# A change to a kernel

A Trainium2 kernel in Tile for eight cores. Each change is traced through the code before it is run; then its result is given, and at the end why.

## The inputs

From the reference program:

~~~python
kernel_name = 'mk_seq_postln_d1_jaxref_r8_65ff3b'
~~~

The reference program's inputs, by name, type and shape, before any split over the cores:

~~~text
L0_attn_hidden_states: bfloat16 [2, 1024, 128]
L0_attn_Wq: bfloat16 [128, 128]
L0_attn_bq: bfloat16 [128]
L0_attn_Wk: bfloat16 [128, 128]
L0_attn_bk: bfloat16 [128]
L0_attn_Wv: bfloat16 [128, 128]
L0_attn_bv: bfloat16 [128]
L0_ffn_ln1_g: bfloat16 [128]
L0_ffn_ln1_b: bfloat16 [128]
L0_ffn_ln2_g: bfloat16 [128]
L0_ffn_ln2_b: bfloat16 [128]
L0_ffn_wq: bfloat16 [128, 128]
L0_ffn_bq: bfloat16 [128]
L0_ffn_wk: bfloat16 [128, 128]
L0_ffn_bk: bfloat16 [128]
L0_ffn_wv: bfloat16 [128, 128]
L0_ffn_bv: bfloat16 [128]
L0_ffn_wo: bfloat16 [128, 128]
L0_ffn_bo: bfloat16 [128]
L0_ffn_gate_w: bfloat16 [128, 8]
L0_ffn_gate_b: bfloat16 [8]
L0_ffn_w1: bfloat16 [8, 128, 512]
L0_ffn_b1: bfloat16 [8, 512]
L0_ffn_w2: bfloat16 [8, 512, 128]
L0_ffn_b2: bfloat16 [8, 128]
~~~

## The kernel

This version passes the check below. Parts that the changes do not touch are left out, as marked.

~~~python
import contextlib
import math
import concourse.bass as bass
from concourse import mybir
BF = mybir.dt.bfloat16
F16 = mybir.dt.float16
F32 = mybir.dt.float32
I32 = mybir.dt.int32
U32 = mybir.dt.uint32
ACT = mybir.ActivationFunctionType
OP = mybir.AluOpType
AX = mybir.AxisListType
ENG = mybir.EngineType
EPS = 1e-5
SCALE = 1.0 / math.sqrt(8.0)
SHIFT2 = 50.0
FW = (130, 128)
ROWS, COVER = 2, 2
ACT_E = ((5, 6, 7), (1, 2, 4, 6, 7))
SUM_LO, SUM_HI = 1e-26, 1e30
GOOD = 8.0 * 128 * 64
def input_shard_spec():
    return {"L0_attn_hidden_states": ("core_a", None, None)}
def redo_with_row_max(tc, ins, out, w, j4, b4):
    nc = tc.nc
    ident, colb, xg = w["ident"], w["colb"], w["xg"]
    with (
        tc.sbuf_pool(name="r_const", bufs=1) as cp,
        tc.sbuf_pool(name="r_work", bufs=2) as wp,
        tc.psum_pool(name="r_S", bufs=1) as psS,
        tc.psum_pool(name="r_T", bufs=1) as psT,
        tc.psum_pool(name="r_M", bufs=2) as psM,
    ):
        f32 = lambda shape, name: cp.tile(shape, F32, name="r_" + name)
        tmp = lambda shape, name: wp.tile(shape, F32, tag=name, name="r_" + name)
        mm = lambda: psM.tile([128, 512], F32, tag="m", name="r_m")
        every = f32([128, 8, 256], "every")
        mine = f32([128, 256], "mine")
        fin_all = cp.tile([128, 8, 256], BF, name="r_finall")
        fin = cp.tile([128, 256], BF, name="r_fin")
        idf = f32([128, 128], "idf")
        nc.vector.tensor_copy(idf[:], ident[:])
# ... lines 43 to 69 left out
        nc.vector.tensor_tensor(out=dist[:], in0=dist[:], in1=dist[:], op=OP.mult)
        nc.vector.tensor_scalar(dist[:], dist[:], 1.5, None, op0=OP.is_gt)
        nc.vector.tensor_tensor(out=dist[:], in0=dist[:], in1=row[:], op=OP.mult)
        nc.vector.tensor_tensor(out=dist[:], in0=dist[:], in1=key[:], op=OP.mult)
        nc.vector.tensor_scalar(dist[:], dist[:], 0.5, -1e30, op0=OP.is_gt, op1=OP.mult)
        WT = cp.tile([128, 3, 128], BF, name="r_WT")
        XT = cp.tile([128, 1024], BF, name="r_XT")
        KT, V, Qm = f32([128, 1024], "KT"), f32([128, 8, 128], "V"), f32([128, 2, 16, 128], "Qm")
        pt = psT.tile([128, 2048], BF, tag="t", name="r_t")
# ... lines 79 to 83 left out
        pt = psT.tile([128, 2048], BF, tag="t", name="r_t")
# ... lines 85 to 87 left out
        def queries(t, wq, bias, src):
            p = mm()
            nc.tensor.matmul(p[:, 0:128], wq, src, start=True, stop=True)
            q = tmp([128, 128], "q")
            nc.vector.tensor_scalar(q[:], p[:, 0:128], bias, None, op0=OP.add)
            for h in range(16):
                nc.vector.tensor_scalar(Qm[:, t, h, :], q[:], hm[:, h : h + 1], None, op0=OP.mult)
        def attend(t, mask):
            o = tmp([128, 128], "o")
            for h in range(16):
                s = psS.tile([128, 1024], F32, tag="s", name="r_s")
# ... lines 99 to 101 left out
                sm = tmp([128, 1024], "sm")
                if mask is None:
                    nc.vector.tensor_scalar(sm[:], s[:], SCALE, None, op0=OP.mult)
                else:
                    nc.vector.tensor_scalar(sm[:], s[:], SCALE, None, op0=OP.mult)
                    nc.vector.tensor_tensor(
                        out=sm[:].rearrange("p (b k) -> p b k", k=64), in0=sm[:].rearrange("p (b k) -> p b k", k=64),
                        in1=mask.unsqueeze(2).broadcast_to([128, 16, 64]), op=OP.add,
                    )
                mx = tmp([128, 1], "mx")
                nc.vector.tensor_reduce(out=mx[:], in_=sm[:], op=OP.max, axis=AX.X)
                nc.vector.tensor_scalar(mx[:], mx[:], -1.0, None, op0=OP.mult)
                p = tmp([128, 1024], "p")
                total = tmp([128, 1], "total")
                nc.scalar.activation(p[:], sm[:], ACT.Exp, bias=mx[:])
                nc.vector.tensor_reduce(out=total[:], in_=p[:], op=OP.add, axis=AX.X)
                ptr = psT.tile([128, 1024], F32, tag="t", name="r_tf")
# ... lines 119 to 129 left out
                nc.vector.reciprocal(rec[:], total[:])
                nc.vector.tensor_scalar(o[:, h * 8 : h * 8 + 8], po[:, 0:8], rec[:], None, op0=OP.mult)
            return o
        def normalise(dst, y):
            st, mv, rs = tmp([128, 6], "st"), tmp([128, 2], "mv"), tmp([128, 1], "rs")
            nc.vector.bn_stats(st[:], y)
            nc.vector.bn_aggr(mv[:], st[:])
            nc.scalar.activation(rs[:], mv[:, 1:2], ACT.Ln, bias=eps[:])
            nc.scalar.activation(rs[:], rs[:], ACT.Exp, scale=-0.5)
            nc.vector.tensor_scalar(dst, y, mv[:, 0:1], rs[:], op0=OP.subtract, op1=OP.mult)
        def transposed(src):
            p = mm()
            nc.tensor.transpose(p[:, 0:128], src, idf[:])
            return p
        res = cp.tile([128, 2, 128], BF, name="r_res")
# ... lines 145 to 147 left out
        nc.vector.tensor_tensor(
            out=y[:], in0=res[:], in1=w["bvb"][:].unsqueeze(1).broadcast_to([128, 2, 128]), op=OP.add
        )
        x1 = f32([128, 2, 128], "x1")
# ... lines 152 to 154 left out
        for i in range(2):
            p = mm()
            sl = slice(i * 512, i * 512 + 512)
            nc.tensor.matmul(p[:], WT[:, 1, :], XT[:, sl], start=True, stop=True)
            nc.vector.tensor_scalar(KT[:, sl], p[:], vcol(1), None, op0=OP.add)
        for c in range(8):
            p = mm()
# ... lines 162 to 175 left out
        with tc.collective(
            replica_groups=[list(range(8))], shared_outs=[every[:], fin_all[:]], sems=2
        ) as cc:
            inc = cc.remote_dma_broadcast_einops(every[:], mine[:], remote_sem=cc.sems[0], repeat="R p f -> S p R f")
# ... lines 180 to 184 left out
            for i in range(2):
                p = mm()
                sl = slice(i * 512, i * 512 + 512)
                nc.tensor.matmul(p[:], wf[:, 1, :], keys[:, sl], start=True, stop=True)
                nc.vector.tensor_scalar(KT[:, sl], p[:], vcol(5), None, op0=OP.add)
            for c in range(8):
                p = mm()
                nc.tensor.matmul(p[:, 0:128], keys[:, c * 128 : c * 128 + 128], wf[:, 2, :], start=True, stop=True)
                nc.vector.tensor_copy(V[:, c, :], p[:, 0:128])
            bvc = f32([128, 128], "bvc")
            nc.vector.tensor_copy(bvc[:], vec[:, 8:9].broadcast_to([128, 128]))
            bo2 = f32([128, 128], "bo2")
            p = mm()
            nc.tensor.matmul(p[:, 0:128], bvc[:], wf[:, 3, :], start=True, stop=True)
            nc.vector.tensor_tensor(out=bo2[:], in0=p[:, 0:128], in1=w["bob"][:], op=OP.add)
            vtf, B1C, b2f = f32([32, 128], "vtf"), f32([128, 32], "B1C"), f32([8, 128], "b2f")
# ... lines 201 to 205 left out
            for t in range(2):
                o = attend(t, None)
                p = transposed(o[:])
                oT = tmp([128, 128], "oT")
# ... lines 210 to 223 left out
                ix = wp.tile([128, 8], U32, tag="ix", name="r_ix")
# ... lines 225 to 227 left out
                nc.vector.tensor_tensor(
                    out=oh[:], in0=w["iota"][:], in1=ix[:, 0:1].broadcast_to([128, 8]), op=OP.is_equal
                )
                p = transposed_rows = mm()
# ... lines 232 to 266 left out
def kernel(tc, ins, outs):
    out = outs[0]
    with tc.sbuf_pool(name="const", bufs=1) as cp:
        flag, kept = main_pass(tc, ins, out, cp)
        with tc.If(flag):
            redo_with_row_max(tc, ins, out, kept, kept["j4"], kept["b4"])
def main_pass(tc, ins, out, cp):
    nc = tc.nc
    A = lambda n: ins["L0_attn_" + n]
    Fn = lambda n: ins["L0_ffn_" + n]
    x2 = A("hidden_states")[0, :, :]
    AD = F16
# ... lines 279 to 284 left out
    ):
        spool = contextlib.ExitStack()
        psS = spool.enter_context(tc.psum_pool(name="psS", bufs=2))
        every = [cp.tile([128, 8, 128], AD, name=f"every{t}") for t in range(2)]
        fin_all = [cp.tile([128, 8, FW[t]], BF, name=f"fin{t}") for t in range(2)]
        mine = [cp.tile([128, 128], AD, name=f"mine{t}") for t in range(2)]
        fin = [cp.tile([128, FW[t]], BF, name=f"fmine{t}") for t in range(2)]
        xg = cp.tile([128, 8, 128], BF, name="xg")
        xsrc = x2.rearrange("(p c) f -> p c f", c=8)
        wqkv = cp.tile([128, 3, 128], BF, name="wqkv")
        colb = cp.tile([128, 9], BF, name="colb")
        col = lambda i, ap: nc.sync.dma_start(out=colb[:, i : i + 1], in_=ap[:].unsqueeze(1))
        ident = cp.tile([128, 128], BF, name="ident")
# ... lines 298 to 308 left out
        hm = cp.tile([128, 16], AD, name="hm")
# ... lines 310 to 319 left out
        warm = cp.tile([128, 512], BF, name="warm")
        nc.vector.memset(warm[:], 0.0)
        pid = nc.partition_id()
        pw = psS.tile([128, 1024], F32, tag="S", name="pw")
        def keep_pe(k, tile=pw, n=512):
            for _ in range(k):
                nc.tensor.matmul(tile[:, 0:n], warm[:, 0:128], warm[:, 0:n], start=True, stop=True)
        keep_pe(2)
        j4 = pid % 4
        b4 = (pid // 4) * 4
        xb = cp.tile([128, 2, 128], BF, name="xb")
        nc.sync.dma_start(out=xb[:, 0, :], in_=x2[bass.ds(j4 * 192 + 128, 128), :])
        bvb = cp.tile([128, 128], BF, name="bvb")
        nc.sync.dma_start(out=bvb[:], in_=A("bv")[:].unsqueeze(0).broadcast_to([128, 128]))
        nc.sync.dma_start(out=xb[0:64, 1, :], in_=x2[bass.ds(j4 * 192 + 256, 64), :])
        for g, base in enumerate((0, 960, 64, 896)):
# ... lines 336 to 342 left out
        w2x = cp.tile([128, 4, 128], BF, name="w2x")
# ... lines 344 to 350 left out
        bob = cp.tile([128, 128], BF, name="bob")
        nc.sync.dma_start(out=bob[:], in_=Fn("bo")[:].unsqueeze(0).broadcast_to([128, 128]))
        col(6, Fn("ln2_g"))
        col(7, Fn("ln2_b"))
        gw = cp.tile([128, 8], BF, name="gw")
        nc.sync.dma_start(out=gw[:], in_=Fn("gate_w")[:, :])
        gb = cp.tile([128, 8], BF, name="gb")
        nc.sync.dma_start(out=gb[:], in_=Fn("gate_b")[:].unsqueeze(0).broadcast_to([128, 8]))
        b2s = cp.tile([8, 128], BF, name="b2s")
        nc.sync.dma_start(out=b2s[:], in_=Fn("b2")[:, :])
        vt = cp.tile([32, 128], BF, name="vt")
        nc.sync.dma_start(out=vt[:], in_=Fn("b1").rearrange("e (c f) -> (e c) f", f=128))
        w1s = cp.tile([128, 8, 512], BF, name="w1s")
        w2s = cp.tile([128, 32, 128], BF, name="w2s")
        def load_experts():
            nc.vector.tensor_copy(w1s[:, 0, 0:1], mine[1][:, 0:1])
            nc.sync.dma_start(out=w1s[:], in_=Fn("w1").rearrange("e h f -> h e f"))
        def load_experts2():
            nc.vector.tensor_copy(w2s[:, 0, 0:1], every[0][:, 0, 0:1])
            nc.sync.dma_start(out=w2s[:], in_=Fn("w2").rearrange("e (c f) h -> f (e c) h", f=128))
        V1 = cp.tile([128, 11, 16, 9], BF, name="V1")
        V2 = cp.tile([128, 8, 16, 9], BF, name="V2")
# ... lines 373 to 375 left out
        hm4 = cp.tile([128, 4], F32, name="hm4")
        bqm = cp.tile([128, 4], F32, name="bqm")
        HM4 = cp.tile([128, 4, 128], AD, name="HM4")
        nc.vector.tensor_reduce(out=hm4[:], in_=hm[:].rearrange("p (r a) -> p a r", a=4), op=OP.add, axis=AX.X)
        nc.vector.tensor_copy(HM4[:], hm4[:].unsqueeze(2).broadcast_to([128, 4, 128]))
        VEC = cp.tile([128, 9], F32, name="VEC")
        nc.gpsimd.tensor_copy(VEC[:, 0:1], colb[:, 0:1])
        nc.gpsimd.tensor_tensor(out=bqm[:], in0=hm4[:], in1=colb[:, 0:1].broadcast_to([128, 4]), op=OP.mult)
        HM = cp.tile([128, 16, 128], AD, name="HM")
        for h in (8, 12, 0, 4):
            nc.gpsimd.tensor_copy(HM[:, h : h + 4, :], hm[:, h : h + 4].unsqueeze(2).broadcast_to([128, 4, 128]))
        bq1, _, g1, b1l, bq2, _, g2, b2l, _ = [VEC[:, i : i + 1] for i in range(9)]
        ones = cp.tile([128, 1], BF, name="ones")
        nc.gpsimd.memset(ones[:], 1.0)
        nc.gpsimd.memset(fin[0][:, 128:130], 0.0)
        iota = cp.tile([128, 8], U32, name="iota")
        nc.gpsimd.iota(iota[:], pattern=[[1, 8]], base=0, channel_multiplier=0)
        ident16 = cp.tile([128, 128], AD, name="ident16")
        nc.gpsimd.tensor_copy(ident16[:], ident[:])
        identf = cp.tile([128, 128], F32, name="identf")
        nc.gpsimd.tensor_copy(identf[:], ident[:])
        mhalf = cp.tile([128, 1], F32, name="mhalf")
        nc.gpsimd.memset(mhalf[:], -0.5)
        epst = cp.tile([128, 1], F32, name="epst")
        nc.gpsimd.memset(epst[:], EPS)
        WT = cp.tile([128, 3, 128], BF, name="WT")
        XT = cp.tile([128, 1088], BF, name="XT")
        KT = cp.tile([128, 1088], AD, name="KT")
        KC = cp.tile([128, 128], AD, name="KC")
        Qs = cp.tile([128, 256], AD, name="Qs")
        KW = cp.tile([128, 320], AD, name="KW")
        Qm4 = cp.tile([128, 4, 128], AD, name="Qm4")
        Qm = cp.tile([128, 2, 16, 128], AD, name="Qm")
        blk = lambda T: T[:, 64:1088].rearrange("p (b k) -> p b k", k=64)
        XTv = XT[:, 64:1088].rearrange("k (p c) -> k c p", c=8)
        pts = [
            psO.tile([128, 1024], BF, tag="O", name="pt0"),
            psO.tile([128, 1024], BF, tag="O", name="pt1"),
            psS.tile([128, 2048], BF, tag="S", name="pt2"),
            psM.tile([128, 1024], BF, tag="m", name="pt3"),
        ]
        ptw = psM.tile([128, 1024], BF, tag="m", name="ptw")
        def xtr(c):
            off = c % 2 * 128
            nc.tensor.transpose(pts[c // 2][:, off : off + 128], xg[:, c, :], ident[:])
        def unpack(g):
            copy = (nc.vector.tensor_copy, nc.scalar.copy)[g % 2]
            copy(XTv[:, 2 * g : 2 * g + 2, :], pts[g][:, 0:256].rearrange("k (c p) -> k c p", p=128))
        def wtr(i, tile, off):
            nc.tensor.transpose(tile[:, off : off + 128], wqkv[:, i, :], ident[:])
# ... lines 426 to 439 left out
        def mask_heads(dst, q, h0, h1):
            nc.vector.tensor_tensor(
                out=dst[:, h0:h1, :], in0=q.unsqueeze(1).broadcast_to([128, h1 - h0, 128]), in1=HM[:, h0:h1, :],
                op=OP.mult,
            )
        pkc = psM.tile([128, 512], F32, tag="m", name="pkc")
# ... lines 446 to 448 left out
        pqa = psO.tile([128, 512], F32, tag="O", name="pqa")
        nc.tensor.matmul(pqa[:, 0:128], WT[:, 0, :], qwin(128), start=True, stop=True)
        pq = psM.tile([128, 512], F32, tag="m", name="pq")
        nc.tensor.matmul(pq[:, 0:192], WT[:, 0, :], qwin(192), start=True, stop=True)
        pkw = psO.tile([128, 512], F32, tag="O", name="pkw")
# ... lines 454 to 460 left out
        nc.vector.scalar_tensor_tensor(
            out=Qm4[:, 2:4, :], in0=pq[:, 0:128].unsqueeze(1).broadcast_to([128, 2, 128]), scalar=bq1,
            in1=HM4[:, 2:4, :], op0=OP.add, op1=OP.mult,
        )
        nc.scalar.copy(KW[:], pkw[:, 0:320])
        nc.vector.tensor_scalar(Qs[:, 0:192], pq[:, 0:192], bq1, None, op0=OP.add)
        ptv = psM.tile([128, 1024], BF, tag="m", name="ptwv")
        nc.tensor.transpose(ptv[:, 0:128], wqkv[:, 2, :], ident[:])
# ... lines 469 to 471 left out
        def kfull(i):
            pk = psM.tile([128, 512], F32, tag="m", name="pkf")
            nc.tensor.matmul(pk[:], WT[:, 1, :], XT[:, 64 + i * 512 : i * 512 + 576], start=True, stop=True)
            nc.vector.tensor_copy(KT[:, 64 + i * 512 : i * 512 + 576], pk[:])
        r4 = lambda ap: ap.rearrange("p (c h d) -> p c h d", h=16, d=8)
        win = lambda T, blk0: T[:, bass.ds(j4 * 192 + 128 + 64 * blk0, 128)]
        def key_cols(T, c):
            if c < 8:
                return T[:, c * 128 : c * 128 + 128]
            return win(T, {8: 0, 9: 2, 10: 3}[c])
        def vproj(chunks, s0, pool, tag):
            n = len(chunks)
            pv = pool.tile([128, 512], F32, tag=tag, name="pv")
            for i, c in enumerate(chunks):
                nc.tensor.matmul(pv[:, i * 128 : i * 128 + 128], key_cols(XT, c), WT[:, 2, :], start=True, stop=True)
            return pv
        def vA():
            pv = vproj([0, 8, 9], 0, psM, "m")
            nc.vector.tensor_copy(V1[:, 0, :, 0:8], pv[:, 0:128].rearrange("p (h d) -> p h d", d=8))
            nc.vector.tensor_copy(V1[:, 8:10, :, 0:8], r4(pv[:, 128:384]))
        def qB():
            pq = psM.tile([128, 512], F32, tag="m", name="pqg")
            for i, (lo, hi, st) in enumerate(((0, 16, 15), (1, 15, 13))):
                nc.tensor.matmul(
                    pq[:, i * 32 : i * 32 + 32], WT[:, 0, :],
                    blk(XT).rearrange("k b (p c) -> k b p c", c=4)[:, lo:hi:st, :, bass.ds(j4, 1)], start=True, stop=True,
                )
            nc.vector.tensor_scalar(Qs[:, 192:256], pq[:, 0:64], bq1, None, op0=OP.add)
            mask_heads(Qm[:, 1], Qs[:, 128:256], 0, 8)
            mask_heads(Qm[:, 1], Qs[:, 128:256], 8, 16)
        def vB(chunks):
            pv = vproj(chunks, 0, psM, "m")
            if chunks[-1] == 10:
                nc.vector.tensor_copy(V1[64:128, 10, :, 0:8], pv[64:128, 384:512].rearrange("p (h d) -> p h d", d=8))
                chunks = chunks[:-1]
            n = len(chunks)
            nc.vector.tensor_copy(V1[:, chunks[0] : chunks[0] + n, :, 0:8], r4(pv[:, 0 : n * 128]))
        xbv = cp.tile([128, 2, 128], F32, name="xbv")
        def resid():
            nc.gpsimd.tensor_tensor(
                out=xbv[:], in0=xb[:], in1=bvb[:].unsqueeze(1).broadcast_to([128, 2, 128]), op=OP.add
            )
        def vecs():
            nc.gpsimd.tensor_copy(VEC[:, 1:9], colb[:, 1:9])
        chk = cp.tile([128, 4, 16], F32, name="chk")
        def safe_count():
            cl = wp.tile([128, 4, 16], F32, tag="cl", name="cl")
            nc.gpsimd.tensor_scalar(cl[:], chk[:], SUM_LO, SUM_HI, op0=OP.max, op1=OP.min)
            nc.vector.tensor_tensor(out=cl[:], in0=cl[:], in1=chk[:], op=OP.is_equal)
            with nc.allow_low_precision("a count up to 64"):
                nc.vector.tensor_reduce(out=fin[0][:, 128:129], in_=cl[:], op=OP.add, axis=AX.XY)
        def all_safe():
            pc = psM.tile([128, 512], F32, tag="m", name="pc")
            nc.tensor.matmul(pc[0:1, 0:8], ones[:], fin_all[0][:, :, 128], start=True, stop=True)
            tot = cp.tile([1, 1], F32, name="tot")
            nc.vector.tensor_reduce(out=tot[:], in_=pc[0:1, 0:8], op=OP.add, axis=AX.X)
            bad = cp.tile([1, 1], I32, name="bad")
            nc.vector.tensor_scalar(bad[:], tot[:], GOOD, None, op0=OP.not_equal)
            return nc.values_load(bad[:], min_val=0, max_val=1, skip_runtime_bounds_check_because="a comparison result")
        with tc.collective(
            replica_groups=[list(range(8))],
            shared_outs=[every[0][:], every[1][:], fin_all[0][:], fin_all[1][:]],
            sems=4,
        ) as cc:
            class Job:
                def __init__(self, pair, KQ, O, V, shift, fix, tot, sset):
                    self.pair, self.KQ, self.O, self.V = pair, KQ, O, V
                    self.shift, self.fix, self.tot, self.sset = shift, fix, tot, sset
                def S(self):
                    self.s = psS.tile([128, 1024], F32, tag="S", name="S")
                    self.pieces, calls = [], []
                    for k, unit in enumerate(self.pair):
                        off = 512 * k
                        for i, (vc, q0, nq, hs) in enumerate(unit):
                            n = len(hs) * nq
                            calls.append((i, k, vc, q0, nq, hs, off, n))
                            self.pieces.append((off, nq, vc, q0, hs))
                            off += n
                        self.width = off
                    for (i, k, vc, q0, nq, hs, off, n) in sorted(calls):
                        nc.tensor.matmul(
                            self.s[:, off : off + n], *self.KQ(vc, hs, q0, nq), start=True, stop=True,
                        )
                def E(self):
                    self.p = pp.tile([128, 1024], BF, tag="P", name="P")
                    w = self.width
                    nc.scalar.activation(self.p[:, 0:w], self.s[:, 0:w], ACT.Exp, bias=self.shift, scale=SCALE)
                def F(self):
                    return any([self.fix(self.p, off, nq, vc, hs) for (off, nq, vc, q0, hs) in self.pieces])
                def PV(self):
                    O, sset = self.O(), self.sset
                    for (off, nq, vc, q0, hs) in self.pieces:
                        if len(hs) == 16:
                            assert sset
                            for r in range(4):
                                nc.tensor.matmul(
                                    O[:, 16 + 4 * r : 20 + 4 * r, :], self.p[:, off + r * 128 : off + r * 128 + 128],
                                    V1[:, vc, 4 * r : 4 * r + 4, :], start=False, stop=(vc == 6), skip_group_check=True,
                                )
                            continue
                        for a, h in enumerate(hs):
                            n = sset.get(h, 0) + nq
                            first = not sset
                            sset[h] = n
                            nc.tensor.matmul(
                                O[q0 : q0 + nq, h, :], self.p[:, off + a * nq : off + (a + 1) * nq], self.V(vc, h),
                                start=first, stop=(n == self.tot), skip_group_check=True,
                            )
            def s1_jobs(t):
                u = []
                hsr = [list(range(4 * r, 4 * r + 4)) for r in range(4)]
                if t == 0:
                    for c in (0, 8, 9):
                        u += [[(c, 0, 128, hs)] for hs in hsr]
                    u = u[0:2] + u[4:12] + u[2:4]
                else:
                    u += [[(0, 0, 128, hs)] for hs in hsr]
                    u += [[(c, 64, 32, list(range(16)))] for c in (2, 3, 4, 5, 6)]
                    near = [[(9, 0, 64, hs), (10, 0, 64, hs)] for hs in hsr]
                    w = [[(1, 64, 48, hs), (7, 64, 64, hs)] for hs in hsr]
                    u += [w[0], near[0], w[1], near[1], w[2], near[2], w[3], near[3]]
                return [u[i : i + 2] for i in range(0, len(u), 2)]
            def fixA(P, off, nq, vc, hs):
                v = P[:, off : off + 512].rearrange("p (h q) -> p h q", h=4)
                if vc == 8:
                    nc.gpsimd.memset(v[0:64, :, 64:128], 0.0)
                elif vc == 9:
                    nc.gpsimd.memset(v[64:128, :, 0:64], 0.0)
                return vc >= 8
            def fixB(P, off, nq, vc, hs):
                if vc == 7:
                    v = P[:, off : off + 256].rearrange("p (h q) -> p h q", h=4)
                    nc.gpsimd.memset(v[:, :, 32:48], 0.0)
                return vc == 7
            nofix = lambda *a: False
            def rstd(var, name, scale=None, act=False):
                rs = wp.tile([128, 1], F32, tag="rs" + name, name="rs")
                if act:
                    nc.scalar.activation(rs[:], var, ACT.Ln, bias=epst[:])
                    nc.scalar.activation(rs[:], rs[:], ACT.Exp, scale=-0.5)
                    return rs
                ve = wp.tile([128, 1], F32, tag="ve" + name, name="ve")
                if scale is None:
                    nc.vector.tensor_scalar(ve[:], var, EPS, None, op0=OP.add)
                else:
                    nc.vector.tensor_scalar(ve[:], var, scale, EPS * EPS, op0=OP.mult, op1=OP.add)
                nc.gpsimd.tensor_tensor(out=rs[:], in0=ve[:], in1=mhalf[:], op=OP.pow)
                return rs
            def stats(y):
                st = wp.tile([128, 6], F32, tag="st", name="st")
                nc.vector.bn_stats(st[:], y)
                mv = wp.tile([128, 2], F32, tag="mv", name="mv")
                nc.vector.bn_aggr(mv[:], st[:])
                return mv[:, 0:1], mv[:, 1:2]
            def normed(O, k, dst):
                rec = wp.tile([128, 16], F32, tag="rec", name="rec")
                nc.vector.reciprocal(rec[:], O[:, 0:16, 8])
                nc.vector.tensor_tensor(
                    out=dst.rearrange("p (h d) -> p h d", d=8), in0=O[:, 0:16, 0:8],
                    in1=rec[:].unsqueeze(2).broadcast_to([128, 16, 8]), op=OP.mult,
                )
                nc.vector.tensor_copy(chk[:, k, :], O[:, 0:16, 8])
            og = cp.tile([128, 16, 9], F32, name="og")
            def take_diag():
                nc.vector.tensor_copy(og[:], OT["1", 1][:, 16:32, :])
            def add_diag():
                for a in range(4):
                    nc.tensor.matmul(
                        OT["1", 1][64:96, a:16:4, :], identf[:, 32 * a : 32 * a + 32],
                        og[:].rearrange("p (r a) d -> p r a d", a=4)[:, :, a, :], start=False, stop=False,
                        skip_group_check=True,
                    )
            x1 = cp.tile([128, 2, 128], F32, name="x1")
            Q2m = cp.tile([128, 2, 16, 128], AD, name="Q2m")
            K2T = cp.tile([128, 2, 512], AD, name="K2T")
            class Fin1:
                def __init__(self, t):
                    self.t = t
                def a(self, O):
                    t = self.t
                    self.y = y = wp.tile([128, 128], F32, tag="y", name="y")
                    normed(O, t, y[:])
                    nc.vector.tensor_tensor(out=y[:], in0=y[:], in1=xbv[:, t, :], op=OP.add)
                    self.m, self.v = stats(y[:])
                    rs = rstd(self.v, "a", 1.0 + EPS)
                    self.z = wp.tile([128, 128], AD, tag="z", name="z")
                    nc.vector.tensor_scalar(self.z[:], y[:], self.m, rs[:], op0=OP.subtract, op1=OP.mult)
                def b(self):
                    t = self.t
                    pz = psM.tile([128, 1024], AD, tag="m", name="pz")
                    nc.tensor.transpose(pz[:, 0:128], self.z[:], ident16[:])
                    nc.vector.tensor_scalar(mine[t][:], pz[:, 0:128], g1, b1l, op0=OP.mult, op1=OP.add)
                    inc = cc.remote_dma_broadcast_einops(
                        every[t][:], mine[t][:], remote_sem=cc.sems[t], repeat="R p f -> S p R f"
                    )
                    cc.wait_inc(cc.sems[t], inc, acquire=[every[t][:]])
                def c(self):
                    t = self.t
                    pq = psM.tile([128, 512], F32, tag="m", name="pq2")
                    nc.tensor.matmul(pq[:, 0:128], w2x[:, 0, :], mine[t][:], start=True, stop=True)
                    q2 = wp.tile([128, 128], AD, tag="q2", name="q2")
                    nc.vector.tensor_scalar(q2[:], pq[:, 0:128], bq2, None, op0=OP.add)
                    mask_heads(Q2m[:, t], q2[:], 0, 8)
                    mask_heads(Q2m[:, t], q2[:], 8, 16)
                def x1a(self):
                    self.rs1 = rstd(self.v, "b")
                def x1b(self):
                    nc.vector.tensor_scalar(
                        x1[:, self.t, :], self.y[:], self.m, self.rs1[:], op0=OP.subtract, op1=OP.mult
                    )
                def d(self):
                    t = self.t
                    pk = psM.tile([128, 512], F32, tag="m", name="pk3")
                    nc.tensor.matmul(pk[:], w2x[:, 1, :], every[t][:, bass.ds(b4, 4), :], start=True, stop=True)
                    nc.vector.tensor_copy(K2T[:, t, 0:128], pk[:, 0:128])
                    nc.vector.tensor_copy(K2T[:, t, 128:512], pk[:, 128:512])
                def e(self):
                    t = self.t
                    pv = psM.tile([128, 512], F32, tag="m", name="pv3")
                    for s in range(4):
                        nc.tensor.matmul(
                            pv[:, s * 128 : s * 128 + 128], every[t][:, bass.ds(b4 + s, 1), :], w2x[:, 2, :],
                            start=True, stop=True,
                        )
                    nc.vector.tensor_copy(V2[:, 4 * t : 4 * t + 4, :, 0:8], r4(pv[:]))
            bo2 = cp.tile([128, 128], F32, name="bo2")
            bvc = cp.tile([128, 128], BF, name="bvc")
            B1C = cp.tile([128, 32], F32, name="B1C")
            NB1 = cp.tile([128, 32], F32, name="NB1")
            B1b = cp.tile([128, 32], BF, name="B1b")
            bw = cp.tile([128, 8], AD, name="bw")
            b2f = [cp.tile([128, 128], AD, name=f"b2f{t}") for t in range(2)]
            esel = cp.tile([128, 8, 128], AD, name="esel")
            dvsel = [cp.tile([8, 1], F32, name=f"dvsel{t}") for t in range(2)]
            def expert_consts():
                for t in range(2):
                    nc.gpsimd.memset(b2f[t][:], 0.0)
                nc.gpsimd.tensor_copy(esel[:], ident16[:, 0:8].unsqueeze(2).broadcast_to([128, 8, 128]))
                for t in range(2):
                    nc.gpsimd.memset(dvsel[t][:], 1.0)
                    for e in ACT_E[t]:
                        nc.gpsimd.affine_select(
                            out=dvsel[t][:], in_=dvsel[t][:], compare_op=OP.not_equal, fill=0.0, base=-e,
                            pattern=[[0, 1]], channel_multiplier=1,
                        )
            def biases():
                pb = psM.tile([128, 512], F32, tag="m", name="pb")
                nc.gpsimd.tensor_copy(bvc[:], VEC[:, 8:9].broadcast_to([128, 128]))
                nc.tensor.matmul(pb[:, 0:128], bvc[:], w2x[:, 3, :], start=True, stop=True)
                nc.vector.tensor_tensor(out=bo2[:], in0=pb[:, 0:128], in1=bob[:], op=OP.add)
                pt = psM.tile([128, 1024], BF, tag="m", name="ptv")
                nc.tensor.transpose(pt[:, 0:32], vt[:], ident[0:32, 0:32])
                nc.vector.tensor_copy(B1C[:], pt[:, 0:32])
                nc.vector.tensor_scalar(NB1[:], B1C[:], -1.0, None, op0=OP.mult)
                nc.vector.tensor_copy(B1b[:], pt[:, 0:32])
            fold = {}
            def fold1(e):
                if e == 0:
                    fold["p"] = psM.tile([128, 512], F32, tag="m", name="pf")
                pf = fold["p"]
                for c in range(4):
                    i = e * 4 + c
                    nc.tensor.matmul(
                        pf[:, e : e + 1], w2s[:, i, :], B1b[:, i : i + 1], start=(c == 0), stop=(c == 3),
                    )
                if e == 7:
                    nc.vector.tensor_copy(bw[:], pf[:, 0:8])
            def fold2():
                pt = psM.tile([128, 1024], AD, tag="m", name="ptf")
                nc.tensor.transpose(pt[0:8, 0:128], bw[:], ident16[:])
                for t in range(2):
                    nc.vector.scalar_tensor_tensor(
                        out=b2f[t][0:8, :], in0=pt[0:8, 0:128], scalar=dvsel[t][:], in1=b2s[:], op0=OP.mult, op1=OP.add
                    )
            late = [None]
            class Tail:
                def __init__(self, t, exposed):
                    self.t, self.exposed = t, exposed
                    self.mids, self.pms, self.pys = {}, {}, {}
                def a(self, O):
                    t = self.t
                    self.on = wp.tile([128, 128], AD, tag="on", name="on")
                    normed(O, 2 + t, self.on[:])
                def pre(self):
                    self.x1b = wp.tile([128, 128], F32, tag="x1b", name="x1b")
                    nc.gpsimd.tensor_tensor(out=self.x1b[:], in0=x1[:, self.t, :], in1=bo2[:], op=OP.add)
                def b(self):
                    pz = psM.tile([128, 1024], AD, tag="m", name="pzo")
                    nc.tensor.transpose(pz[:, 0:128], self.on[:], ident16[:])
                    self.onT = wp.tile([128, 128], AD, tag="onT", name="onT")
                    nc.vector.tensor_copy(self.onT[:], pz[:, 0:128])
                def c(self):
                    po = psM.tile([128, 512], F32, tag="m", name="po")
                    nc.tensor.matmul(po[:, 0:128], self.onT[:], w2x[:, 3, :], start=True, stop=True)
                    self.x2t = wp.tile([128, 128], F32, tag="x2t", name="x2t")
                    nc.vector.tensor_tensor(out=self.x2t[:], in0=po[:, 0:128], in1=self.x1b[:], op=OP.add)
                    self.m, v = stats(self.x2t[:])
                    self.rs = rstd(v, "c", act=self.exposed)
                def c2(self):
                    m, rs = self.m, self.rs
                    self.z = wp.tile([128, 128], AD, tag="z2", name="z2")
                    nc.vector.tensor_scalar(self.z[:], self.x2t[:], m, rs[:], op0=OP.subtract, op1=OP.mult)
                    self.acc0 = wp.tile([128, 128], F32, tag="acc0", name="acc0")
                    nc.gpsimd.tensor_tensor(out=self.acc0[:], in0=self.x2t[:], in1=x1[:, self.t, :], op=OP.add)
                def d(self):
                    pz = psM.tile([128, 1024], AD, tag="m", name="pz2")
                    nc.tensor.transpose(pz[:, 0:128], self.z[:], ident16[:])
                    self.pz = pz
                    if not self.exposed:
                        self.d2()
                def d2(self):
                    self.h2 = wp.tile([128, 128], AD, tag="h2", name="h2")
                    nc.vector.tensor_scalar(self.h2[:], self.pz[:, 0:128], g2, b2l, op0=OP.mult, op1=OP.add)
                def gate(self):
                    pg = psM.tile([128, 512], F32, tag="m", name="pg")
                    nc.tensor.matmul(pg[:, 0:8], self.h2[:], gw[:], start=True, stop=True)
                    self.lgt = wp.tile([128, 8], F32, tag="lgt", name="lgt")
                    nc.vector.tensor_tensor(out=self.lgt[:], in0=pg[:, 0:8], in1=gb[:], op=OP.add)
                def ga(self):
                    self.mx = wp.tile([128, 8], F32, tag="mx", name="mx")
                    nc.vector.max(self.mx[:], self.lgt[:])
                def gb(self):
                    self.ix = wp.tile([128, 8], U32, tag="ix", name="ix")
                    nc.vector.max_index(self.ix[:], self.mx[:], self.lgt[:])
                def gc(self):
                    self.oh = wp.tile([128, 8], F32, tag="oh", name="oh")
                    nc.vector.tensor_tensor(
                        out=self.oh[:], in0=iota[:], in1=self.ix[:, 0:1].broadcast_to([128, 8]), op=OP.is_equal
                    )
                def ohb_(self):
                    self.ohb = wp.tile([128, 8], AD, tag="ohb", name="ohb")
                    nc.vector.tensor_copy(self.ohb[:], self.oh[:])
                def w1(self, e):
                    if late[0]:
                        pm = late[0].tile([128, 512], F32, tag="t", name="pmt")
                    else:
                        pm = psM.tile([128, 512], F32, tag="m", name="pm")
                    for f in range(4):
                        nc.tensor.matmul(
                            pm[:, f * 128 : f * 128 + 128], w1s[:, e, f * 128 : f * 128 + 128], self.h2[:],
                            start=True, stop=True,
                        )
                    self.pms[e] = pm
                def relu(self, e):
                    pm = self.pms[e]
                    mid = wp.tile([128, 512], AD, tag="mid", name="mid", bufs=4)
# ... lines 818 to 821 left out
                    else:
                        nc.vector.tensor_tensor(
                            out=mid[:].rearrange("p (c q) -> p c q", c=4),
                            in0=pm[:].rearrange("p (c q) -> p c q", c=4),
                            in1=NB1[:, e * 4 : e * 4 + 4].unsqueeze(2).broadcast_to([128, 4, 128]), op=OP.max,
                        )
                    self.mids[e] = mid
                def wr(self, e):
                    self.w1(e)
                    self.relu(e)
                def gate2(self):
                    pz = psM.tile([128, 1024], AD, tag="m", name="pz3")
                    nc.tensor.transpose(pz[0:8, 0:128], self.ohb[:], ident16[:])
                    self.ohT = wp.tile([8, 128], AD, tag="ohT", name="ohT")
                    nc.vector.tensor_copy(self.ohT[:], pz[0:8, 0:128])
                def gate3(self):
                    pbb = psO.tile([128, 512], F32, tag="O", name="pbb")
                    nc.tensor.matmul(pbb[:, 0:128], self.ohT[:], b2f[self.t][0:8, :], start=True, stop=True)
                    nc.vector.tensor_tensor(out=self.acc0[:], in0=pbb[:, 0:128], in1=self.acc0[:], op=OP.add)
                def w2(self, e):
                    mid = self.mids[e]
                    if late[0] and e % 2:
                        py = psM.tile([128, 512], F32, tag="m", name="py")
                    else:
                        py = psO.tile([128, 512], F32, tag="O", name="py")
                    if self.exposed:
                        nc.tensor.matmul(py[:, 0:128], esel[:, e, :], b2f[self.t][:], start=True, stop=False)
                    for f in range(4):
                        nc.tensor.matmul(
                            py[:, 0:128], mid[:, f * 128 : f * 128 + 128], w2s[:, e * 4 + f, :],
                            start=(not self.exposed and f == 0), stop=(f == 3),
                        )
                    self.pys[e] = py
                def acc(self, e):
                    nc.vector.scalar_tensor_tensor(
                        out=self.acc0[:], in0=self.pys[e][:, 0:128], scalar=self.oh[:, e : e + 1], in1=self.acc0[:],
                        op0=OP.mult, op1=OP.add,
                    )
                def wa(self, e):
                    self.w2(e)
                    self.acc(e)
                def fin1(self):
                    self.fin1a()
                    self.fin1b()
                def fin1a(self):
                    self.st = wp.tile([128, 6], F32, tag="st", name="st")
                    nc.vector.bn_stats(self.st[:], self.acc0[:])
                def fin1b(self):
                    mv = wp.tile([128, 2], F32, tag="mv", name="mv")
                    nc.vector.bn_aggr(mv[:], self.st[:])
                    self.m = mv[:, 0:1]
                    self.rs = rstd(mv[:, 1:2], "f", act=self.exposed)
                def fin2(self):
                    t = self.t
                    eng = nc.vector if self.exposed else nc.gpsimd
                    eng.tensor_scalar(
                        fin[t][:, 0:128], self.acc0[:], self.m, self.rs[:], op0=OP.subtract, op1=OP.mult
                    )
                    inc = cc.remote_dma_broadcast_einops(
                        fin_all[t][:], fin[t][:], remote_sem=cc.sems[2 + t], repeat="R p f -> S p R f"
                    )
                    cc.wait_inc(cc.sems[2 + t], inc, acquire=[fin_all[t][:]])
            OT = {}
            def O1(t):
                def get():
                    if ("1", t) not in OT:
                        OT["1", t] = psO.tile([128, 16 + 16 * t, 9], F32, tag="O", name=f"O1{t}")
                    return OT["1", t]
                return get
            def O2(t):
                def get():
                    if ("2", t) not in OT:
                        OT["2", t] = psO.tile([128, 16, 9], F32, tag="O", name=f"O2{t}")
                    return OT["2", t]
                return get
            def kq(K, Q):
                return lambda vc, hs, q0, nq: (K(vc, slice(0, 128)), Q[:, hs[0] : hs[0] + len(hs), q0 : q0 + nq])
            def kq_rows(K, Q):
                def get(vc, hs, q0, nq):
                    rows = slice(hs[0] * 8, hs[0] * 8 + 32)
                    return K(vc, rows), Q[rows, :, q0 : q0 + nq]
                return get
            def K1f(vc, rows):
                if vc == 0:
                    return KC[rows, :]
                if vc >= 8:
                    lo = {8: 0, 9: 128, 10: 192}[vc]
                    return KW[rows, lo : lo + 128]
                return KT[rows, vc * 128 : vc * 128 + 128]
            V1f = lambda vc, h: V1[:, vc, h, :]
            K2f = lambda vc, rows: K2T[rows, vc // 4, (vc % 4) * 128 : (vc % 4) * 128 + 128]
            V2f = lambda vc, h: V2[:, vc, h, :]
            jobs = []
            for t in range(2):
                ss = {}
                tot = 384 if t == 0 else 128 + 128 + 112
                jobs += [
                    Job(p, kq(K1f, Qm[:, t]), O1(t), V1f, 0.0, fixA if t == 0 else fixB, tot, ss) for p in s1_jobs(t)
                ]
            for j in jobs[0:ROWS]:
                j.KQ = kq_rows(K1f, Qm4)
            nA1 = 6
            n1 = len(jobs)
            s2 = []
            for t in range(2):
                ss = {}
                us = [[(vc, 0, 128, list(range(4 * r, 4 * r + 4)))] for vc in range(8) for r in range(4)]
                s2 += [
                    Job(us[i : i + 2], kq(K2f, Q2m[:, t]), O2(t), V2f, -SHIFT2, nofix, 1024, ss)
                    for i in range(0, 32, 2)
                ]
            jobs += s2[0:8] + s2[16 : 16 + COVER] + s2[8:16] + s2[16 + COVER :]
            n = len(jobs)
            nA2 = n1 + 16 + COVER
            f1 = [Fin1(t) for t in range(2)]
            tl = [Tail(0, False), Tail(1, True)]
            fill, pre = {}, {}
            before = lambda i, f: pre.setdefault(i, []).append(f)
            at = lambda i, f: fill.setdefault(i, []).append(f)
            at(0, qB)
            at(1, lambda: vB([1, 2, 3, 4]))
            at(2, lambda: vB([5, 6, 7, 10]))
            at(4, resid)
            at(n1 + 5, expert_consts)
            at(3, lambda: kfull(0))
            at(4, lambda: kfull(1))
            at(nA1, vecs)
            at(nA1 + 5, take_diag)
            before(nA1 + 7, add_diag)
            s = nA1 - 1
            at(s, lambda: f1[0].a(OT["1", 0]))
            at(s + 3, f1[0].b)
            at(s + 4, f1[0].c)
            at(s + 5, f1[0].x1a)
            at(s + 7, f1[0].x1b)
            before(s + 7, f1[0].d)
            at(s + 8, f1[0].e)
            at(s + 7, load_experts2)
            s = n1 - 1
            at(s, lambda: f1[1].a(OT["1", 1]))
            at(s + 3, f1[1].b)
            at(s + 4, f1[1].c)
            at(s + 6, f1[1].d)
            at(s + 7, f1[1].e)
            at(s + 3, load_experts)
            at(s + 5, f1[1].x1a)
            at(s + 8, f1[1].x1b)
            at(s + 9, biases)
            at(s + 10, tl[0].pre)
            at(s + 10, tl[1].pre)
            for e in range(8):
                at(s + 10 + e // 2, lambda e=e: fold1(e))
            at(s + 15, fold2)
            s = nA2 - 1
            t0 = tl[0]
            at(s, lambda: t0.a(OT["2", 0]))
            at(s + 1, t0.b)
            at(s + 2, t0.c)
            at(s + 2, t0.c2)
            before(s + 5, t0.d)
            for f in (t0.gate, t0.ga, t0.gb, t0.gc, t0.ohb_, lambda: t0.wr(0)):
                at(s + 5, f)
            at(s + 6, lambda: t0.wr(1))
            at(s + 7, t0.gate2)
            at(s + 7, lambda: t0.wa(0))
            at(s + 8, t0.gate3)
            at(s + 8, lambda: t0.wr(2))
            at(s + 9, lambda: t0.wa(1))
            at(s + 10, lambda: t0.wr(3))
            at(s + 11, lambda: t0.wa(2))
            at(s + 12, lambda: t0.wr(4))
            at(s + 13, lambda: t0.wa(3))
            jobs[0].S()
            jobs[0].E()
            jobs[1].S()
            jobs[1].E()
            pwo = psO.tile([128, 512], F32, tag="O", name="pwo")
            keep_pe(2, pwo)
            vA()
            keep_pe(1, pwo)
            pend = []
            for i in range(n):
                if i + 2 < n:
                    jobs[i + 2].S()
                    jobs[i + 2].E()
                for f in pre.get(i, []):
                    f()
                for j in pend:
                    j.PV()
                pend = []
                if jobs[i].F():
                    pend.append(jobs[i])
                else:
                    jobs[i].PV()
                for f in fill.get(i, []):
                    f()
            spool.close()
            mids = lambda b: out[b, 128:896, :].rearrange("(j p) f -> p j f", p=192)
            with tc.psum_pool(name="psT", bufs=4) as psT:
                t1 = tl[1]
                def keep_warm(k):
                    for _ in range(k):
                        pw = psT.tile([128, 512], F32, tag="t", name="pw")
                        nc.tensor.matmul(pw[:], warm[:, 0:128], warm[:], start=True, stop=True)
                late[0] = psT
                t1.a(OT["2", 1])
# ... lines 1028 to 1059 left out
                t1.relu(3)
                t1.wa(0)
                t1.wr(4)
                t1.wa(1)
                t1.wr(5)
                t1.wa(2)
                t1.wr(6)
                t0.fin2()
                t1.wa(3)
                t1.wr(7)
                for e in range(4, 8):
                    t1.wa(e)
                for b in range(2):
                    nc.sync.dma_start(out=mids(b)[0:128], in_=fin_all[0][:, 4 * b : 4 * b + 4, 0:128])
# ... lines 1074 to 1091 left out
~~~

## The check

Each version is built for the chip and then run in the instruction-level simulator with its race detector on. The run must end, and the outputs must be finite and agree with the reference within bounds. A version can fail by a data race, a semaphore race, a deadlock, NaN or inf, wrong values, a read of memory that it has not written, or a refusal by the build. The simulator fills memory that was never written with NaN and refuses most reads of bytes that still belong to an earlier tile. Tile gives a tile its slot at its first write; tiles of one tag take their slots in the order in which the code first writes them, while other ready work may be reordered; a deadlock over slots is found when the kernel is built.

## Change 1, to the kernel above

~~~diff
--- before.py
+++ after.py
@@ -15,7 +15,7 @@
 SCALE = 1.0 / math.sqrt(8.0)
 SHIFT2 = 50.0
 FW = (130, 128)
-ROWS, COVER = 2, 2
+ROWS, COVER = 2, 3
 ACT_E = ((5, 6, 7), (1, 2, 4, 6, 7))
 SUM_LO, SUM_HI = 1e-26, 1e30
 GOOD = 8.0 * 128 * 64
@@ -511,8 +511,10 @@
             nc.gpsimd.tensor_tensor(
                 out=xbv[:], in0=xb[:], in1=bvb[:].unsqueeze(1).broadcast_to([128, 2, 128]), op=OP.add
             )
+        bvc = cp.tile([128, 128], BF, name="bvc")
         def vecs():
             nc.gpsimd.tensor_copy(VEC[:, 1:9], colb[:, 1:9])
+            nc.gpsimd.tensor_copy(bvc[:], VEC[:, 8:9].broadcast_to([128, 128]))
         chk = cp.tile([128, 4, 16], F32, name="chk")
         def safe_count():
             cl = wp.tile([128, 4, 16], F32, tag="cl", name="cl")
@@ -534,6 +536,7 @@
             sems=4,
         ) as cc:
             class Job:
+                clear = None
                 def __init__(self, pair, KQ, O, V, shift, fix, tot, sset):
                     self.pair, self.KQ, self.O, self.V = pair, KQ, O, V
                     self.shift, self.fix, self.tot, self.sset = shift, fix, tot, sset
@@ -560,6 +563,9 @@
                     return any([self.fix(self.p, off, nq, vc, hs) for (off, nq, vc, q0, hs) in self.pieces])
                 def PV(self):
                     O, sset = self.O(), self.sset
+                    if self.clear is not None:
+                        nc.tensor.matmul(O[:], warm[:, 0:128], warm[:, 0:288], start=True, stop=False, skip_group_check=True)
+                        sset["zero"] = 0
                     for (off, nq, vc, q0, hs) in self.pieces:
                         if len(hs) == 16:
                             assert sset
@@ -585,11 +591,11 @@
                         u += [[(c, 0, 128, hs)] for hs in hsr]
                     u = u[0:2] + u[4:12] + u[2:4]
                 else:
-                    u += [[(0, 0, 128, hs)] for hs in hsr]
-                    u += [[(c, 64, 32, list(range(16)))] for c in (2, 3, 4, 5, 6)]
+                    g = [[(c, 64, 32, list(range(16)))] for c in (2, 3, 4, 5, 6)]
                     near = [[(9, 0, 64, hs), (10, 0, 64, hs)] for hs in hsr]
                     w = [[(1, 64, 48, hs), (7, 64, 64, hs)] for hs in hsr]
-                    u += [w[0], near[0], w[1], near[1], w[2], near[2], w[3], near[3]]
+                    c0 = [[(0, 0, 128, hs)] for hs in hsr]
+                    u += c0[0:2] + [w[0], near[0], w[1], near[1], w[2], near[2], w[3], near[3]] + g + c0[2:4]
                 return [u[i : i + 2] for i in range(0, len(u), 2)]
             def fixA(P, off, nq, vc, hs):
                 v = P[:, off : off + 512].rearrange("p (h q) -> p h q", h=4)
@@ -695,7 +701,6 @@
                         )
                     nc.vector.tensor_copy(V2[:, 4 * t : 4 * t + 4, :, 0:8], r4(pv[:]))
             bo2 = cp.tile([128, 128], F32, name="bo2")
-            bvc = cp.tile([128, 128], BF, name="bvc")
             B1C = cp.tile([128, 32], F32, name="B1C")
             NB1 = cp.tile([128, 32], F32, name="NB1")
             B1b = cp.tile([128, 32], BF, name="B1b")
@@ -716,7 +721,6 @@
                         )
             def biases():
                 pb = psM.tile([128, 512], F32, tag="m", name="pb")
-                nc.gpsimd.tensor_copy(bvc[:], VEC[:, 8:9].broadcast_to([128, 128]))
                 nc.tensor.matmul(pb[:, 0:128], bvc[:], w2x[:, 3, :], start=True, stop=True)
                 nc.vector.tensor_tensor(out=bo2[:], in0=pb[:, 0:128], in1=bob[:], op=OP.add)
                 pt = psM.tile([128, 1024], BF, tag="m", name="ptv")
@@ -918,6 +922,8 @@
                 jobs += [
                     Job(p, kq(K1f, Qm[:, t]), O1(t), V1f, 0.0, fixA if t == 0 else fixB, tot, ss) for p in s1_jobs(t)
                 ]
+                if t == 1:
+                    jobs[-9].clear = ss
             for j in jobs[0:ROWS]:
                 j.KQ = kq_rows(K1f, Qm4)
             nA1 = 6
@@ -942,12 +948,12 @@
             at(1, lambda: vB([1, 2, 3, 4]))
             at(2, lambda: vB([5, 6, 7, 10]))
             at(4, resid)
-            at(n1 + 5, expert_consts)
+            at(n1 + 9, expert_consts)
             at(3, lambda: kfull(0))
             at(4, lambda: kfull(1))
             at(nA1, vecs)
-            at(nA1 + 5, take_diag)
-            before(nA1 + 7, add_diag)
+            at(nA1 + 7, take_diag)
+            before(nA1 + 8, add_diag)
             s = nA1 - 1
             at(s, lambda: f1[0].a(OT["1", 0]))
             at(s + 3, f1[0].b)
@@ -990,7 +996,7 @@
             at(s + 10, lambda: t0.wr(3))
             at(s + 11, lambda: t0.wa(2))
             at(s + 12, lambda: t0.wr(4))
-            at(s + 13, lambda: t0.wa(3))
+            at(s + 12, lambda: t0.wa(3))
             jobs[0].S()
             jobs[0].E()
             jobs[1].S()
~~~

### Trace

1. The diff, hunk by hunk.
 - `ROWS, COVER = 2, 3`: one more t=1 second-stage job goes ahead of `s2[8:16]`; `nA2` goes from 33 to 34.
 - `bvc` is now declared earlier, and its fill moves from `biases` into `vecs` (GpSimd, SBUF).
 - `Job.clear` and an extra matmul in `PV`: it writes all of `O[:]` (PSUM, tag "O") from `warm` and puts a key into `sset`.
 - `s1_jobs(1)`: a new unit order. This touches the "S" tiles in PSUM, the "P" tiles, and the pairing.
 - `jobs[-9].clear = ss` for t=1.
 - `expert_consts` moves from n1+5 to n1+9; `take_diag` to nA1+7; `add_diag` to before nA1+8.
 - The last printed `wa(3)` moves from s+13 to s+12.

2. COVER. With n1 = 6 + 9 = 15, the order is s2[0:8] at 15..22, s2[16:19] at 23..25, s2[8:16] at 26..33, s2[19:32] at 34..46, and n = 47. Job 23's `S` is issued at i=21 and reads `Q2m[:, 1]`, which `f1[1].c` writes at fill 14+4 = 18. The t=1 jobs at 23..25 use vc 0 and 1, hence `K2T[:, 0]`, written by `f1[0].d` before i=12. Job 26 (vc 4) has its `S` at i=24; `f1[1].d` writes `K2T[:, 1]` at fill 20. O2(1) is first touched at i=23, as before. s = nA2-1 = 33, and `t0.a` at fill 33 follows job 33, the last t=0 job. Slot s+12 = 45 < 47 exists; there `wr(4)` precedes `wa(3)`, and `wa(3)` uses the mid from `wr(3)` at 43. The printed lines close this hunk.

3. `bvc`. `vecs` runs at fill 6: `VEC[:, 1:9]` is written, then `bvc` is copied from `VEC[:, 8:9]`. Both are GpSimd instructions. The Trainium skill's GPSIMD page warns that program order alone does not order the Q7 cores across partitions, but each partition here is read by the core that wrote it, and the semaphores are generated from the tile accesses. `biases` reads `bvc` at fill 14+9 = 23. The old declaration is removed, so the name has one definition. Closed.

4. The clear. `jobs[-9]` after the t=1 list is appended is index 15-9 = 6, the first t=1 job. `ss` is `{}` but not None, so `if self.clear is not None` holds. `O` is [128, 32, 9] = 288 fp32 columns, 1152 bytes, within one bank; `warm[:, 0:288]` is 288 zeros wide. Both operands are BF and in SBUF, and `warm` was memset at the start. The passing code already mixes a 2-D output with a 3-D moving operand of equal count, and here the ranks are reversed; nothing printed forbids that.
 Why it is needed: `w` writes rows 64..111 and so sets the bits of quadrant 96..127 for its columns, while rows 112..127 are first given data by `c0`. The skill's PSUM page says bits are set per quadrant × column, so stale rows 112..127 would be added to. With c0[2:4] last, heads 8..15 meet that case; the zero matmul writes every row and makes every later addition start from 0. `sset["zero"] = 0` makes `first` false for all later pieces and satisfies `assert sset`. Head keys are integers, so there is no clash. Per head: 128 + (48+64) + (64+64) = 368 = tot. Closed.

5. The new unit order by hand:
 u = c0_0, c0_1, w0, near0, w1, near1, w2, near2, w3, near3, g2, g3, g4, g5, g6, c0_2, c0_3, which is 17 units and 9 jobs.
 Job 6 = (c0_0, c0_1); 7 = (w0, near0); 8 = (w1, near1); 9 = (w2, near2); 10 = (w3, near3); 11 = (g2, g3); 12 = (g4, g5); 13 = (g6, c0_2); 14 = (c0_3).
 Are the operands there? Job 7's `S` is issued at i=5 and reads KT columns 128..255 and 896..1023. `kfull(0)` writes 64..575 at fill 3 and `kfull(1)` writes 576..1087 at fill 4, both earlier. `V1` 1 and 7 come from fills 1 and 2. These close.

6. Diagonals. Job 13 holds vc 6 and vc 0, so `fixB` returns False and its `PV` is issued at i=13. `take_diag` at fill 13 therefore follows the last g unit. `add_diag` at pre 14 comes after `take_diag` and before job 14's `PV`; `f1[1].a` at fill 14 follows both. All use start=False on set bits. Closed.

7. What does `S` write in a pair whose first unit is `w`? `off = 512 * k` restarts per unit. For job 7, k=0: vc 1 has n = 4*48 = 192 at 0..191, and vc 7 has n = 4*64 = 256 at 192..447. Then k=1 sets off = 512: vc 9 at 512..767 and vc 10 at 768..1023. `self.width = off` = 1024. Columns 448..511 are written by none of the four matmuls.

 `E` then issues `nc.scalar.activation(self.p[:, 0:w], self.s[:, 0:w], ...)` with w = 1024, reading 448..511 on all 128 partitions. Did the old order have that hole? Its pairs were (g6, w0), (near0, w1), (near1, w2), (near2, w3), (near3): `w` always came second, at 512..959, with width 960, and the first unit always filled 512 columns. There was no hole.

8. Could anything fill 448..511? `self.s` is a fresh `psS.tile([128, 1024], F32, tag="S")` for each job, with two slots. Job 7's tile takes over a slot that an earlier job used, whose data cover those columns. No printed line memsets an S tile, and the new zero matmul writes `O`, not `s`. So the bytes in 448..511 still belong to an earlier tile when the exponential reads them. That no later matmul uses `p[:, 448:512]` (the pieces stop at 448 and resume at 512) does not help, since the read itself is what the simulator refuses. Jobs 8, 9 and 10 repeat the hole. This is found in the printed lines, without `attend` or `relu`.

9. Remaining place: `expert_consts` at fill 24. `fold2`, at 14+15 = 29, reads `dvsel` and `b2f` after it. `esel` is read only by the exposed tail. Closed.

10. Weighing. The read of columns 448..511 of job 7's S tile happens on every schedule and every core, first at the `E` issued in trip i=5, before any collective result is used. Nothing else found fails. The forecast is a refused read of bytes that this tile never wrote.

Verdict before the run: it reads memory that it has not written, or goes out of bounds (chance of passing: 4 in 100).

### Result

The version read memory that it had not written, or went out of bounds.

~~~text
concourse.bass_interp.WorkerFailure: Worker process crashed during simulation: 1 (exit code 1), 2 (exit code 1), 3 (exit code 1), 4 (exit code 1), 5 (exit code 1), 6 (exit code 1), 7 (exit code 1), 8 (exit code 1)
Worker 1 raised RuntimeError: Attempt to read data for psum tensor S_402 (id: 27) accessed memory that's potentially conflicting with
- S_365 (line 544, id: 23)
(The other workers' errors are in this exception's `raised`, and on stderr.)
~~~

## Trying a fix

Steps 7 and 8 found it: `S_402`, id 27, is the tile being read, and `S_365`, id 23, allocated at line 544, owned those bytes earlier. The repair must make the first unit fill 512 columns; putting each `near` before its `w` cures all four pairs without extra instructions.

~~~diff
--- before.py
+++ after.py
@@ -596,5 +596,5 @@
                     w = [[(1, 64, 48, hs), (7, 64, 64, hs)] for hs in hsr]
                     c0 = [[(0, 0, 128, hs)] for hs in hsr]
-                    u += c0[0:2] + [w[0], near[0], w[1], near[1], w[2], near[2], w[3], near[3]] + g + c0[2:4]
+                    u += c0[0:2] + [near[0], w[0], near[1], w[1], near[2], w[2], near[3], w[3]] + g + c0[2:4]
                 return [u[i : i + 2] for i in range(0, len(u), 2)]
             def fixA(P, off, nq, vc, hs):
~~~

In jobs 7 to 10, `near` fills columns 0..511 and `w` fills 512..959, with width 960, so the exponential reads only written columns. Offsets in `fixB` and `PV` follow the pieces, the job contents and head totals stay the same, and no unit crosses a bank. The remaining risk is a fault hidden so far behind this early stop: the zero matmul, the late diagonal addition or `COVER`. Their recount finds none. Chance of passing: 88 in 100.

The patched version passed the check.

The run confirms that the refused read is gone and that nothing else in the change fails the check; the patched version was not run on a chip. The patch cures the fault: the exponential in jobs 7 to 10 now reads only columns that its own tile's matmuls write. It gives up only the `w`-first order inside four pairs. The try said that the repair "must" make the first unit fill 512 columns. That is one way, not the only one: two exponentials per job, one over the columns of each unit, would also read only written columns, at the price of an extra instruction. The zero matmul and the moved fills passed with it, and no run tested them alone.

## Why change 1 failed

The deciding rule, which refuses a read of bytes that still belong to an earlier tile, comes from the check. `S` and `E` are unchanged; what protected them before was that `w` always stood second, behind a unit of 512 columns.

Only the checker is shown to object: by the code, `PV` uses no column of `p` in 448..511, so the exponentials of stale PSUM reach no output.

The trace in hindsight. The forecast was right. Steps 7 and 8 decided it.

Step 1: the `wa(3)` that moves is `t0.wa(3)`, which is not the last one printed, since `t1.wa(3)` stands further down; nothing rests on it.

Step 4: "rows 112..127 are first given data by `c0`" is false for heads 8..15. In `w`, vc 7 has q0 = 64 and nq = 64, so it writes rows 64..127 before `c0`; vc 1, rows 64..111, sets the quadrant's bits just before it. The need for the zero matmul stands.

Step 9: "reads `dvsel` and `b2f`" is false: `fold2` reads `dvsel` and `b2s` and writes `b2f`.

The patched version keeps the zero matmul, the moved `bvc`, COVER 3 and the moved fills, and together they pass in the simulator.

To carry over. When units of different widths are reordered into pairs placed at fixed column offsets, recount the columns each first unit writes against the single span that the next instruction reads.
